# Completion counting for the embedding gathers: the first chunk's gathers and the later chunks' gathers, with every wait on them

A Trainium2 kernel in raw Bass, reviewed for correctness before it was run.

## The reference

~~~python
import numpy as np
import jax
import jax.numpy as jnp
def _softmax(x, axis=-1):
    return jax.nn.softmax(x, axis=axis)
def _gelu(x):
    return jax.nn.gelu(x, approximate=True)
def _silu(x):
    return jax.nn.silu(x)
def _sigmoid(x):
    return jax.nn.sigmoid(x)
def _layernorm(x, axis=-1, eps=1e-05):
    m = jnp.mean(x, axis=axis, keepdims=True)
    v = jnp.var(x, axis=axis, keepdims=True)
    return (x - m) / jnp.sqrt(v + eps)
def _scatter_add(tgt, idx, src, axis=0):
    return tgt.at[idx].add(src)
def _segment_sum(src, seg, n):
    return jax.ops.segment_sum(src, seg, n)
kernel_name = 'mk_dlrm_tower_d1_rec_r8_0ae9fb'
def setup_inputs(seed: int=0):
    np.random.seed(seed)
    _w = jnp.asarray
    def _rec_inputs():
        import jax
        import jax.numpy as jnp
        _tk = jax.random.key(seed)
        dense_ctx = jax.random.normal(jax.random.fold_in(_tk, 190), (1024, 16), jnp.float32)
        ids = jnp.stack([jax.random.randint(jax.random.fold_in(_tk, 200 + f), (1024,), 0, v, jnp.int32) for f, v in enumerate([12500, 12500, 1000, 1000, 12500, 1250, 125000, 1250, 1250, 12500, 1250, 125000, 125000, 1000, 12500, 1250, 1000, 12500, 1000, 1250, 12500, 125000, 1000, 1000, 125000, 1250, 125000, 125000, 1000, 12500, 12500, 12500, 1000, 125000, 12500, 1000, 12500, 12500, 12500])], axis=1)
        tbl_0 = 0.05 * jax.random.normal(jax.random.fold_in(_tk, 500 + 0), (12500, 16), jnp.float32)
        tbl_1 = 0.05 * jax.random.normal(jax.random.fold_in(_tk, 500 + 1), (12500, 16), jnp.float32)
        tbl_2 = 0.05 * jax.random.normal(jax.random.fold_in(_tk, 500 + 2), (1000, 16), jnp.float32)
        tbl_3 = 0.05 * jax.random.normal(jax.random.fold_in(_tk, 500 + 3), (1000, 16), jnp.float32)
        tbl_4 = 0.05 * jax.random.normal(jax.random.fold_in(_tk, 500 + 4), (12500, 16), jnp.float32)
        tbl_5 = 0.05 * jax.random.normal(jax.random.fold_in(_tk, 500 + 5), (1250, 16), jnp.float32)
        tbl_6 = 0.05 * jax.random.normal(jax.random.fold_in(_tk, 500 + 6), (125000, 16), jnp.float32)
        tbl_7 = 0.05 * jax.random.normal(jax.random.fold_in(_tk, 500 + 7), (1250, 16), jnp.float32)
        tbl_8 = 0.05 * jax.random.normal(jax.random.fold_in(_tk, 500 + 8), (1250, 16), jnp.float32)
        tbl_9 = 0.05 * jax.random.normal(jax.random.fold_in(_tk, 500 + 9), (12500, 16), jnp.float32)
        tbl_10 = 0.05 * jax.random.normal(jax.random.fold_in(_tk, 500 + 10), (1250, 16), jnp.float32)
        tbl_11 = 0.05 * jax.random.normal(jax.random.fold_in(_tk, 500 + 11), (125000, 16), jnp.float32)
        tbl_12 = 0.05 * jax.random.normal(jax.random.fold_in(_tk, 500 + 12), (125000, 16), jnp.float32)
        tbl_13 = 0.05 * jax.random.normal(jax.random.fold_in(_tk, 500 + 13), (1000, 16), jnp.float32)
        tbl_14 = 0.05 * jax.random.normal(jax.random.fold_in(_tk, 500 + 14), (12500, 16), jnp.float32)
        tbl_15 = 0.05 * jax.random.normal(jax.random.fold_in(_tk, 500 + 15), (1250, 16), jnp.float32)
        tbl_16 = 0.05 * jax.random.normal(jax.random.fold_in(_tk, 500 + 16), (1000, 16), jnp.float32)
        tbl_17 = 0.05 * jax.random.normal(jax.random.fold_in(_tk, 500 + 17), (12500, 16), jnp.float32)
        tbl_18 = 0.05 * jax.random.normal(jax.random.fold_in(_tk, 500 + 18), (1000, 16), jnp.float32)
        tbl_19 = 0.05 * jax.random.normal(jax.random.fold_in(_tk, 500 + 19), (1250, 16), jnp.float32)
        tbl_20 = 0.05 * jax.random.normal(jax.random.fold_in(_tk, 500 + 20), (12500, 16), jnp.float32)
        tbl_21 = 0.05 * jax.random.normal(jax.random.fold_in(_tk, 500 + 21), (125000, 16), jnp.float32)
        tbl_22 = 0.05 * jax.random.normal(jax.random.fold_in(_tk, 500 + 22), (1000, 16), jnp.float32)
        tbl_23 = 0.05 * jax.random.normal(jax.random.fold_in(_tk, 500 + 23), (1000, 16), jnp.float32)
        tbl_24 = 0.05 * jax.random.normal(jax.random.fold_in(_tk, 500 + 24), (125000, 16), jnp.float32)
        tbl_25 = 0.05 * jax.random.normal(jax.random.fold_in(_tk, 500 + 25), (1250, 16), jnp.float32)
        tbl_26 = 0.05 * jax.random.normal(jax.random.fold_in(_tk, 500 + 26), (125000, 16), jnp.float32)
        tbl_27 = 0.05 * jax.random.normal(jax.random.fold_in(_tk, 500 + 27), (125000, 16), jnp.float32)
        tbl_28 = 0.05 * jax.random.normal(jax.random.fold_in(_tk, 500 + 28), (1000, 16), jnp.float32)
        tbl_29 = 0.05 * jax.random.normal(jax.random.fold_in(_tk, 500 + 29), (12500, 16), jnp.float32)
        tbl_30 = 0.05 * jax.random.normal(jax.random.fold_in(_tk, 500 + 30), (12500, 16), jnp.float32)
        tbl_31 = 0.05 * jax.random.normal(jax.random.fold_in(_tk, 500 + 31), (12500, 16), jnp.float32)
        tbl_32 = 0.05 * jax.random.normal(jax.random.fold_in(_tk, 500 + 32), (1000, 16), jnp.float32)
        tbl_33 = 0.05 * jax.random.normal(jax.random.fold_in(_tk, 500 + 33), (125000, 16), jnp.float32)
        tbl_34 = 0.05 * jax.random.normal(jax.random.fold_in(_tk, 500 + 34), (12500, 16), jnp.float32)
        tbl_35 = 0.05 * jax.random.normal(jax.random.fold_in(_tk, 500 + 35), (1000, 16), jnp.float32)
        tbl_36 = 0.05 * jax.random.normal(jax.random.fold_in(_tk, 500 + 36), (12500, 16), jnp.float32)
        tbl_37 = 0.05 * jax.random.normal(jax.random.fold_in(_tk, 500 + 37), (12500, 16), jnp.float32)
        tbl_38 = 0.05 * jax.random.normal(jax.random.fold_in(_tk, 500 + 38), (12500, 16), jnp.float32)
        _rk = jax.random.fold_in(_tk, 7)
        W_top1 = 0.05 * jax.random.normal(jax.random.fold_in(_tk, 801), (400, 512), jnp.float32)
        W_top2 = 0.0441942 * jax.random.normal(jax.random.fold_in(_tk, 802), (512, 256), jnp.float32)
        W_top3 = 0.0625 * jax.random.normal(jax.random.fold_in(_tk, 803), (256, 1), jnp.float32)
        b_top1 = jnp.zeros((512,), jnp.float32)
        b_top2 = jnp.zeros((256,), jnp.float32)
        return (dense_ctx, ids, tbl_0, tbl_1, tbl_2, tbl_3, tbl_4, tbl_5, tbl_6, tbl_7, tbl_8, tbl_9, tbl_10, tbl_11, tbl_12, tbl_13, tbl_14, tbl_15, tbl_16, tbl_17, tbl_18, tbl_19, tbl_20, tbl_21, tbl_22, tbl_23, tbl_24, tbl_25, tbl_26, tbl_27, tbl_28, tbl_29, tbl_30, tbl_31, tbl_32, tbl_33, tbl_34, tbl_35, tbl_36, tbl_37, tbl_38, W_top1, b_top1, W_top2, b_top2, W_top3)
    dense_ctx, ids, tbl_0, tbl_1, tbl_2, tbl_3, tbl_4, tbl_5, tbl_6, tbl_7, tbl_8, tbl_9, tbl_10, tbl_11, tbl_12, tbl_13, tbl_14, tbl_15, tbl_16, tbl_17, tbl_18, tbl_19, tbl_20, tbl_21, tbl_22, tbl_23, tbl_24, tbl_25, tbl_26, tbl_27, tbl_28, tbl_29, tbl_30, tbl_31, tbl_32, tbl_33, tbl_34, tbl_35, tbl_36, tbl_37, tbl_38, W_top1, b_top1, W_top2, b_top2, W_top3 = _rec_inputs()
    def _L0_rec_setup():
        import jax, jax.numpy as jnp
        import numpy as np
        B, F0, D = (512, 39, 16)
        CIN = [128, 128, 128]
        def _cin_layer(X0, Xi, W, b):
            H = W.shape[0]
            F0_, Fi = (X0.shape[1], Xi.shape[1])
            Wr = W.reshape(H, F0_, Fi)
            return jnp.einsum('hjk,bjd,bkd->bhd', Wr, X0, Xi) + b[None, :, None]
        key = jax.random.key(seed)
        ks = jax.random.split(key, 4)
        x = jax.random.normal(ks[0], (B, F0, D), dtype=jnp.float32)
        fields = [F0] + CIN
        inp = {'embedded_features': x}
        for i in range(len(CIN)):
            cin = F0 * fields[i]
            cout = fields[i + 1]
            kw = jax.random.fold_in(ks[1], i)
            inp[f'W{i}'] = jax.random.normal(kw, (cout, cin), dtype=jnp.float32) / np.sqrt(cin)
            inp[f'b{i}'] = jnp.zeros((cout,), dtype=jnp.float32)
        return inp
    _L0_rec_all = _L0_rec_setup()
    _L0_rec_in = {k: v for k, v in _L0_rec_all.items() if k in ('W0', 'b0', 'W1', 'b1', 'W2', 'b2')}
    del _L0_rec_all
    return {'dense_ctx': dense_ctx, 'ids': ids, 'tbl_0': tbl_0, 'tbl_1': tbl_1, 'tbl_2': tbl_2, 'tbl_3': tbl_3, 'tbl_4': tbl_4, 'tbl_5': tbl_5, 'tbl_6': tbl_6, 'tbl_7': tbl_7, 'tbl_8': tbl_8, 'tbl_9': tbl_9, 'tbl_10': tbl_10, 'tbl_11': tbl_11, 'tbl_12': tbl_12, 'tbl_13': tbl_13, 'tbl_14': tbl_14, 'tbl_15': tbl_15, 'tbl_16': tbl_16, 'tbl_17': tbl_17, 'tbl_18': tbl_18, 'tbl_19': tbl_19, 'tbl_20': tbl_20, 'tbl_21': tbl_21, 'tbl_22': tbl_22, 'tbl_23': tbl_23, 'tbl_24': tbl_24, 'tbl_25': tbl_25, 'tbl_26': tbl_26, 'tbl_27': tbl_27, 'tbl_28': tbl_28, 'tbl_29': tbl_29, 'tbl_30': tbl_30, 'tbl_31': tbl_31, 'tbl_32': tbl_32, 'tbl_33': tbl_33, 'tbl_34': tbl_34, 'tbl_35': tbl_35, 'tbl_36': tbl_36, 'tbl_37': tbl_37, 'tbl_38': tbl_38, 'W_top1': W_top1, 'b_top1': b_top1, 'W_top2': W_top2, 'b_top2': b_top2, 'W_top3': W_top3, 'L0_rec_W0': _L0_rec_in['W0'], 'L0_rec_b0': _L0_rec_in['b0'], 'L0_rec_W1': _L0_rec_in['W1'], 'L0_rec_b1': _L0_rec_in['b1'], 'L0_rec_W2': _L0_rec_in['W2'], 'L0_rec_b2': _L0_rec_in['b2']}
def reference(dense_ctx, ids, tbl_0, tbl_1, tbl_2, tbl_3, tbl_4, tbl_5, tbl_6, tbl_7, tbl_8, tbl_9, tbl_10, tbl_11, tbl_12, tbl_13, tbl_14, tbl_15, tbl_16, tbl_17, tbl_18, tbl_19, tbl_20, tbl_21, tbl_22, tbl_23, tbl_24, tbl_25, tbl_26, tbl_27, tbl_28, tbl_29, tbl_30, tbl_31, tbl_32, tbl_33, tbl_34, tbl_35, tbl_36, tbl_37, tbl_38, W_top1, b_top1, W_top2, b_top2, W_top3, L0_rec_W0, L0_rec_b0, L0_rec_W1, L0_rec_b1, L0_rec_W2, L0_rec_b2):
    import jax
    import jax.numpy as jnp
    def _L0_rec_ref(embedded_features, W0, b0, W1, b1, W2, b2):
        import jax, jax.numpy as jnp
        import numpy as np
        B, F0, D = (512, 39, 16)
        CIN = [128, 128, 128]
        def _cin_layer(X0, Xi, W, b):
            H = W.shape[0]
            F0_, Fi = (X0.shape[1], Xi.shape[1])
            Wr = W.reshape(H, F0_, Fi)
            return jnp.einsum('hjk,bjd,bkd->bhd', Wr, X0, Xi) + b[None, :, None]
        X0 = embedded_features
        Ws = [(W0, b0), (W1, b1), (W2, b2)]
        Xi = X0
        res = []
        for W, b in Ws:
            Xi = _cin_layer(X0, Xi, W, b)
            res.append(Xi.sum(axis=2))
        return jnp.concatenate(res, axis=1)
    e = jnp.stack([tbl_0[ids[:, 0]], tbl_1[ids[:, 1]], tbl_2[ids[:, 2]], tbl_3[ids[:, 3]], tbl_4[ids[:, 4]], tbl_5[ids[:, 5]], tbl_6[ids[:, 6]], tbl_7[ids[:, 7]], tbl_8[ids[:, 8]], tbl_9[ids[:, 9]], tbl_10[ids[:, 10]], tbl_11[ids[:, 11]], tbl_12[ids[:, 12]], tbl_13[ids[:, 13]], tbl_14[ids[:, 14]], tbl_15[ids[:, 15]], tbl_16[ids[:, 16]], tbl_17[ids[:, 17]], tbl_18[ids[:, 18]], tbl_19[ids[:, 19]], tbl_20[ids[:, 20]], tbl_21[ids[:, 21]], tbl_22[ids[:, 22]], tbl_23[ids[:, 23]], tbl_24[ids[:, 24]], tbl_25[ids[:, 25]], tbl_26[ids[:, 26]], tbl_27[ids[:, 27]], tbl_28[ids[:, 28]], tbl_29[ids[:, 29]], tbl_30[ids[:, 30]], tbl_31[ids[:, 31]], tbl_32[ids[:, 32]], tbl_33[ids[:, 33]], tbl_34[ids[:, 34]], tbl_35[ids[:, 35]], tbl_36[ids[:, 36]], tbl_37[ids[:, 37]], tbl_38[ids[:, 38]]], axis=1)
    z = _L0_rec_ref(e, L0_rec_W0, L0_rec_b0, L0_rec_W1, L0_rec_b1, L0_rec_W2, L0_rec_b2)
    z = z.reshape(z.shape[0], -1)
    h = jnp.concatenate([z, dense_ctx], axis=1)
    h = jnp.maximum(h @ W_top1 + b_top1, 0.0)
    h = jnp.maximum(h @ W_top2 + b_top2, 0.0)
    y = h @ W_top3
    return y
_drawn_inputs = setup_inputs
def setup_inputs(seed=0):
    import zlib
    import numpy as np
    out = dict(_drawn_inputs(seed))
    spreads = {'b_top1': (0.0, 0.1),
     'b_top2': (0.0, 0.1),
     'L0_rec_b0': (0.0, 0.1),
     'L0_rec_b1': (0.0, 0.1),
     'L0_rec_b2': (0.0, 0.1)}
    factors = {'tbl_0': 8.0,
     'tbl_1': 5.963,
     'tbl_2': 4.986,
     'tbl_3': 6.957,
     'tbl_4': 8.0,
     'tbl_5': 8.0,
     'tbl_6': 8.0,
     'tbl_7': 6.735,
     'tbl_8': 8.0,
     'tbl_9': 8.0,
     'tbl_10': 8.0,
     'tbl_11': 6.469,
     'tbl_12': 8.0,
     'tbl_13': 8.0,
     'tbl_14': 4.332,
     'tbl_15': 5.595,
     'tbl_16': 8.0,
     'tbl_17': 8.0,
     'tbl_18': 8.0,
     'tbl_19': 5.919,
     'tbl_20': 7.489,
     'tbl_21': 8.0,
     'tbl_22': 8.0,
     'tbl_23': 8.0,
     'tbl_24': 8.0,
     'tbl_25': 7.338,
     'tbl_26': 6.098,
     'tbl_27': 8.0,
     'tbl_28': 8.0,
     'tbl_29': 8.0,
     'tbl_30': 6.345,
     'tbl_31': 6.51,
     'tbl_32': 8.0,
     'tbl_33': 7.057,
     'tbl_34': 8.0,
     'tbl_35': 7.594,
     'tbl_36': 8.0,
     'tbl_37': 6.473,
     'tbl_38': 8.0,
     'L0_rec_W0': 3.251}
    for name, (base, spread) in spreads.items():
        noise = np.random.default_rng([zlib.crc32(name.encode()), seed]).standard_normal(out[name].shape)
        drawn = base * np.exp(spread * noise) if base else spread * noise
        out[name] = jnp.asarray(drawn.astype(out[name].dtype))
    for name, factor in factors.items():
        out[name] = (out[name] * factor).astype(out[name].dtype)
    return out
~~~

## The kernel before

This version failed with a semaphore race:

~~~text
SemaphoreRace: Activation (I-2357) waits for semaphore $125 gathered >= 624, which can be met by Pool (I-765) (incremented it to 16), Pool (I-768) (incremented it to 32), Pool (I-771) (incremented it to 48), Pool (I-774) (incremented it to 64), Pool (I-777) (incremented it to 80), Pool (I-780) (incremented it to 96), Pool (I-783) (incremented it to 112), Pool (I-786) (incremented it to 128), Pool (I-789) (incremented it to 144), Pool (I-792) (incremented it to 160), Pool (I-795) (incremented it to 176), Pool (I-798) (incremented it to 192), Pool (I-801) (incremented it to 208), Pool (I-804) (incremented it to 224), Pool (I-807) (incremented it to 240), Pool (I-810) (incremented it to 256), Pool (I-813) (incremented it to 272), Pool (I-816) (incremented it to 288), Pool (I-819) (incremented it to 304), Pool (I-822) (incremented it to 320), Pool (I-825) (incremented it to 336), Pool (I-828) (incremented it to 352), Pool (I-831) (incremented it to 368), Pool (I-834) (incremented it to 384), Pool (I-837) (incremented it to 400), Pool (I-840) (incremented it to 416), Pool (I-843) (incremented it to 432), Pool (I-846) (incremented it to 448), Pool (I-849) (incremented it to 464), Pool (I-852) (incremented it to 480), Pool (I-855) (incremented it to 496), Pool (I-858) (incremented it to [cut]
~~~

Parts that the change does not touch are left out, as marked.

~~~python
import concourse.bass as bass
from concourse import mybir
from contextlib import ExitStack
from collections import namedtuple
FIELDS, D, H = 39, 16, 128
P = 128
TABLES = FIELDS
def build_tower(nc, dense_ctx, ids, tables, W_top1, b_top1, W_top2, b_top2, W_top3, W0, b0, W1, b1, W2, b2, out):
    f32, f32r, i32 = mybir.dt.float32, mybir.dt.float32r, mybir.dt.int32
    ALU = mybir.AluOpType
    ACT = mybir.ActivationFunctionType
    AX = mybir.AxisListType
    BATCH = ids.shape[0]
    CHUNKS = BATCH // P
    COLS = D * P
    HALF = COLS // 2
    SHIFTS = FIELDS // 2 + 1
    WRAPPED = FIELDS + SHIFTS
    TURNED = max(WRAPPED, P // 2 + 1)
    PER_TILE = P // FIELDS
    PAIR_TILES = -(-SHIFTS // PER_TILE)
    SHIFTS_OF = [PER_TILE] * PAIR_TILES
    TILE_ROWS = PER_TILE * FIELDS
    ROWS_OF = [TILE_ROWS] * PAIR_TILES
    COPY_ROWS = FIELDS + PER_TILE * (PAIR_TILES - 1)
    BANK = 512
    GROUP = BANK // H
    GROUPS = -(-FIELDS // GROUP)
    TILES = 2 * PAIR_TILES
    TILE = [(half, t) for half in range(2) for t in range(PAIR_TILES)]
    SLOT_BEFORE = [16 * sum(SHIFTS_OF[TILE[k][1]] for k in range(i % 2, i, 2)) for i in range(TILES + 2)]
    RING = 4
    SAMPLES_PER_G = P // D
    G_GROUPS = P // SAMPLES_PER_G
    GCOLS = FIELDS + 1
    M1, M2 = W_top1.shape[1], W_top2.shape[1]
    DENSE = dense_ctx.shape[1]
    ACT_GROUPS = [(0, 2, 4, 5, 7, 9) for d in range(D)]
    WIDTH = [min(GROUP, FIELDS - GROUP * g) for g in range(GROUPS)]
    ACT_BEFORE = [[sum(WIDTH[h] for h in range(g) if h in ACT_GROUPS[d]) for g in range(GROUPS + 1)]
                  for d in range(D)]
    DVE_BEFORE = [[sum(WIDTH[:g]) - ACT_BEFORE[d][g] for g in range(GROUPS + 1)] for d in range(D)]
    TERMS = [ACT_BEFORE[d][GROUPS] + 2 for d in range(D)]
    SUM_AFTER = {1: (0,), 3: (1, 2), 6: (3,)}
    SUM_PARTS = 4
    SUM_WIDTH = H // SUM_PARTS
# ... lines 47 to 55 left out
    COPY_AT, CUR_FROM = (1, 5), 3
    X0T_AT, X0T_BANK = ((5, 0), (5, 2), (8, 9), (9, 9)), (1, 0, 1, 1)
    G_AT = ((2, 7), (3, 1), (3, 4), (3, 7), (4, 1), (4, 4), (4, 7), (5, 5), (5, 7), (5, 9), (6, 1), (6, 4), (6, 7),
            (7, 1), (7, 4), (7, 7))
    G_OUT_AT = [(d, g + 3) if g < 7 else (d + 1, g - 7) for d, g in G_AT]
# ... lines 61 to 64 left out
    DENSE_AT, DENSE_OUT_AT = (13, 9), (14, 3)
# ... lines 66 to 68 left out
    Y_AT, Y_OUT_AT = (2, 5), (2, 8)
    assert len(Z2_PLACES) == FIELDS
    Plan = namedtuple("Plan", "move_at x0t_at x0t_out_at first_made x1_hi_at x1_lo_at gathers index_slice")
    EVERY_STEP = Plan(move_at=(4, 2), x0t_at=X0T_AT, x0t_out_at=((5, 3), (5, 5), (9, 3), (10, 3)), first_made=7,
                      x1_hi_at={1: (6, 7), 0: (14, 7)}, x1_lo_at={1: (6, 9), 0: (15, 1)},
                      gathers=(3, 3, 2, 2, 0, 2, 4, 2, 3, 2, 3, 2, 3, 2, 4, 2), index_slice=5)
    FIRST_STEP = Plan(move_at=(5, 2), x0t_at=((6, 0), (6, 2), (9, 9), (10, 9)),
# ... lines 76 to 104 left out
    HI_AT = 7
    BLOCK_SLOTS = 4
# ... lines 107 to 112 left out
    QUARTERS = 4
    ctx = ExitStack()
    with ctx:
        def sb(name, shape, dt=f32):
            return ctx.enter_context(nc.sbuf_tensor(name, shape, dt))
        def sem(name):
            return ctx.enter_context(nc.semaphore(name))
# ... lines 120 to 135 left out
        own = sb("own", [P, SAMPLES_PER_G])
        ids_sb = sb("ids_sb", [P, CHUNKS, FIELDS], i32)
        idx = sb("idx", [P, FIELDS], i32)
        e_in = sb("e_in", [P, FIELDS, D])
        e_both = sb("e_both", [P, WRAPPED + FIELDS, D])
        e_mid = e_both[:, 0:WRAPPED, :]
        e_cur = e_both[:, WRAPPED:WRAPPED + FIELDS, :].rearrange("p f d -> p (f d)").rearrange(
            "p (d f) -> p d f", f=FIELDS)
# ... lines 144 to 168 left out
        ring = ctx.enter_context(nc.psum_tensor("ring", [P, RING, BANK], f32))
        l0_ps = ctx.enter_context(nc.psum_tensor("l0_ps", [P, HALF], f32))
        side = ctx.enter_context(nc.psum_tensor("side", [P, 2, BANK], f32))
        def pair_slot(chunk, i):
            s = i % 2
            return (pairs[:, s, :], pair_in[s],
                    loads(chunk, s) + SLOT_BEFORE[i] + 16 * SHIFTS_OF[TILE[i][1]])
        def loads(chunk, s):
            turned = sum(16 * SHIFTS_OF[TILE[i][1]] for i in range(PAIR_TILES + 1) if i % 2 == s)
            return SLOT_BEFORE[TILES + s] * chunk - turned
        triples = terms[:, :, :, :, :].rearrange("p x a t b -> p (x a t b)")
        HALF_D = D // 2
        x = 0
        spread = []
        for n in (TILE_ROWS, COPY_ROWS * PER_TILE, TILE_ROWS, TILE_ROWS):
            spread.append(triples[:, x:x + n * HALF_D].rearrange("p (r d) -> p r d", d=HALF_D))
            x += n * HALF_D
        rep_rows, tile_rows = (spread[0], spread[2]), (spread[1], spread[3])
        def in_threes(first, count, step, half):
            one = e_both[:, first:first + count, HALF_D * half:HALF_D * (half + 1)]
            return bass.AP(tensor=one.tensor, offset=one.offset,
                           ap=[one.ap[0], [D, count], [step * D, PER_TILE], [1, HALF_D]])
        def threes(rows):
            return rows.rearrange("p (f n) d -> p f n d", n=PER_TILE)
        y_dram = out.rearrange("(c p) o -> p (c o)", p=P)
        y_last = out[(CHUNKS - 1) * P:CHUNKS * P, :].rearrange("b o -> o b")
        x0_dram = nc.dram_tensor("x0_scratch", [D, P, FIELDS], f32, kind="Internal").ap()
        x2_dram = nc.dram_tensor("x2_scratch", [D, P, H], f32, kind="Internal").ap()
        w0_in, w2_in, ids_in, dense_in, small_in, top_in = (
            sem(n) for n in ("w0_in", "w2_in", "ids_in", "dense_in", "small_in", "top_in"))
        w1_in = [sem(f"w1_in{i}") for i in range(-(-GROUPS // W1_PIECE))]
        consts_made, zeroed, own_made, e_cleared = (
            sem("consts_made"), sem("zeroed"), sem("own_made"), sem("e_cleared"))
        dense_cleared = sem("dense_cleared")
        bias_ps = sem("bias_ps")
        bias_sums, v_made = sem("bias_sums"), sem("v_made")
        setup_ps, setup_hi, setup_lo = sem("setup_ps"), sem("setup_hi"), sem("setup_lo")
        w2_ps, w2_ready = sem("w2_ps"), sem("w2_ready")
        idx_ready, gathered, e_mid_ready, e_cur_ready = (
            sem("idx_ready"), sem("gathered"), sem("e_mid_ready"), sem("e_cur_ready"))
        x0t_ps, x0t_ready, x0_out, xb_in = sem("x0t_ps"), sem("x0t_ready"), sem("x0_out"), sem("xb_in")
        rep_in = sem("rep_in")
        pair_in = [sem(f"pair_in{s}") for s in range(2)]
        first_ps, rep_made = sem("first_ps"), sem("rep_made")
        rep_spread, tiles_spread = sem("rep_spread"), sem("tiles_spread")
        pair_made, pair_hi, pair_lo, pair_used = sem("pair_made"), sem("pair_hi"), sem("pair_lo"), sem("pair_used")
        x1_hi_ready, x1_lo_ready, z0_summed, z0_ready = (
            sem("x1_hi_ready"), sem("x1_lo_ready"), sem("z0_summed"), sem("z0_ready"))
        y_group, act_group, dve_unit = sem("y_group"), sem("act_group"), sem("dve_unit")
        x2_done = sem("x2_done")
        x2_out = [sem(f"x2_out{i}") for i in range(2)]
        x2_in = sem("x2_in")
        dense_ps, dense_ready = sem("dense_ps"), sem("dense_ready")
        block_made, g_ps, g_ready = sem("block_made"), sem("g_ps"), sem("g_ready")
        z2_ps, z2_ready, h1_ps, h1_ready, h2_ps, h2_ready, y_ps, y_ready, y_out = (
            sem(n) for n in ("z2_ps", "z2_ready", "h1_ps", "h1_ready", "h2_ps", "h2_ready", "y_ps", "y_ready",
                             "y_out"))
        h1_part = sem("h1_part")
        h1_even, h1_odd, h2_even, h2_odd = sem("h1_even"), sem("h1_odd"), sem("h2_even"), sem("h2_odd")
        LAST_G_BANKS = 3
        def last_g_bank(r):
            if r % LAST_G_BANKS == LAST_G_BANKS - 1:
                return side[:, 1, 0:SAMPLES_PER_G * GCOLS]
            x = r % LAST_G_BANKS * BANK
            return l0_ps[:, x:x + SAMPLES_PER_G * GCOLS]
        block = ctx.enter_context(nc.Block())
        def by_group(ap):
            return ap.rearrange("p (g b) -> p b g", b=SAMPLES_PER_G)
        def scale_of(j, d):
            return e_mid[:, j, d:d + 1] if d < CUR_FROM else e_cur[:, d, j:j + 1]
        def twos(ap):
            return ap.rearrange("p (a b) -> p a b", b=2)
        def term(d, t):
            return terms[:, d % 2, :, t, :]
        def after(eng, semaphore, count):
            if not isinstance(count, int) or count > 0:
                eng.wait_ge(semaphore, count)
        def steps(eng, first, step, tail, unrolled=False):
            first()
            step(0, 0, layer1=True, following=True, previous=False, mlp=False, gathers=True)
            step(1, 1, layer1=True, following=True, previous=True, mlp=False, gathers=True)
            if unrolled:
                for c in range(2, CHUNKS - 2):
                    step(c, c % 2, layer1=True, following=True, previous=True, mlp=True, gathers=True)
            else:
                with eng.Fori(2, CHUNKS - 3, 2) as c:
# ... lines 255 to 261 left out
        FIRST_TILES = PAIR_TILES + 1
        REP_PS = [2, PAIR_TILES + 3]
# ... lines 264 to 272 left out
        SETUP_V = -(-PAIR_TILES // 4)
        SETUP = SETUP_V + SETUP_W1
# ... lines 275 to 281 left out
        def _(sp):
            sp.dma_start(ids_sb[:, :, :], ids.rearrange("(c p) f -> p c f", p=P)).then_inc(ids_in, 16)
            sp.dma_start(w0_raw, W0).then_inc(w0_in, 16)
            for i, loaded in enumerate(w1_in):
# ... lines 286 to 353 left out
                    rep(c + 1, 0)
                    for i in range(PAIR_TILES):
                        pair_tile(c + 1, i)
                        if i in X2_WRITES:
                            x2_write(c, X2_WRITES[i])
                    rep(c + 1, 1)
                    pair_tile(c + 1, PAIR_TILES)
                if layer1 and not following:
                    after(sp, x0_out, 16 * CHUNKS)
                    after(sp, block_made, G_GROUPS * c)
                    sp.dma_start(xb[:, :, :], x0_dram.rearrange("d (b g) f -> (d b) g f", g=G_GROUPS)
                                 ).then_inc(xb_in, 16)
                    for q in range(QUARTERS):
                        if q == QUARTERS - 1:
                            after(sp, dense_ps, c)
                            sp.dma_start(dense_raw[:, :], dense_ctx[c * P:(c + 1) * P, :]).then_inc(dense_in, 16)
                        x2_write(c, q)
                        if q == 0:
                            after(sp, g_ps, G_GROUPS * c)
                        after(sp, x2_out[q % 2], 32 * c + 16 * (q // 2 + 1))
                        n = D // QUARTERS
                        sp.dma_start(x2_r[q * n * SAMPLES_PER_G:(q + 1) * n * SAMPLES_PER_G, :, :],
                                     x2_dram[q * n:(q + 1) * n, :, :].rearrange("d (b g) h -> (d b) g h", g=G_GROUPS)
                                     ).then_inc(x2_in, 16)
            def tail():
                sp.wait_ge(y_ready, CHUNKS - 1)
                with nc.allow_non_contiguous_dma(reason="a thousand words off the partitions"):
                    sp.dma_start(y_dram[:, 0:CHUNKS - 1], y_sb[:, 0:CHUNKS - 1]).then_inc(y_out, 16)
                sp.wait_ge(y_ready, CHUNKS)
                sp.dma_start(y_last, y_row).then_inc(y_out, 16)
            def first():
                sp.wait_ge(setup_ps, SETUP)
                sp.dma_start(w12_raw, W2).then_inc(w2_in, 16)
                sp.wait_ge(x0t_ready, 4)
            steps(sp, first, step, tail, unrolled=True)
            sp.wait_ge(y_out, 32)
            for i in range(2):
                sp.wait_ge(x2_out[i], 32 * CHUNKS)
            sp.wait_ge(x0_out, 16 * CHUNKS)
        @block.gpsimd
        def _(pool):
            def gather(dst, indices, f):
                nc.gpsimd.indirect_dma_start(
                    dst[:, f, :], None, tables[f], bass.IndirectOffsetOnAxis(ap=indices[:, f:f + 1], axis=0)
                ).then_inc(gathered, 16)
            nc.gpsimd.memset(ident[:, :], 0.0).then_inc(zeroed, 1)
            pool.wait_ge(zeroed, 1)
            nc.gpsimd.affine_select(out=ident[:, :], in_=ident[:, :], compare_op=ALU.not_equal, fill=1.0, base=0,
                                    pattern=[[-1, P]], channel_multiplier=1).then_inc(consts_made, 1)
            pool.wait_ge(ids_in, 16)
            for f in range(FIELDS):
                gather(e_mid, ids_sb[:, 0, :], f)
            def first():
                for f in range(FIELDS - late(0)):
                    gather(e_in, ids_sb[:, 1, :], f)
            def step(c, odd, layer1, following, previous, mlp, gathers):
                def next_index():
                    pool.wait_ge(gathered, 16 * FIELDS * (c + 2))
                    nc.gpsimd.tensor_copy(idx[:, :], ids_sb[:, c + 2, :]).then_inc(idx_ready, 1)
                    pool.wait_ge(idx_ready, c + 1)
                    pool.wait_ge(e_mid_ready, c + 2)
                def multiply_pairs(chunk, i):
                    half, t = TILE[i]
                    n = TILES * chunk + i
                    rows = ROWS_OF[t]
                    products, loaded, count = pair_slot(chunk, i)
                    if isinstance(chunk, int) and chunk == 0 and i == PAIR_TILES + 1:
                        pool.wait_ge(pair_made, n)
                    if isinstance(chunk, int) and chunk == 0:
                        pool.wait_ge(rep_made, 4)
                    else:
                        after(pool, rep_in, 16 * PER_TILE * (2 * chunk + half - 1))
                    after(pool, loaded, count)
                    nc.gpsimd.tensor_tensor(products[0:rows, :], x0_rep[0:rows, :], products[0:rows, :],
                                            ALU.mult).then_inc(pair_made, 1)
                def lower_pairs(chunk, i):
                    n = TILES * chunk + i
                    rows = ROWS_OF[TILE[i][1]]
                    if isinstance(chunk, int) and chunk == 0 and i == PAIR_TILES + 1:
                        pool.wait_ge(pair_lo, n)
                    after(pool, pair_hi, n + 1)
                    after(pool, pair_used, n - 1)
                    nc.gpsimd.tensor_tensor(pairs_lo[0:rows, i % 2, :], pair_slot(chunk, i)[0][0:rows, :],
                                            pairs_hi[0:rows, i % 2, :].bitcast(f32),
                                            ALU.subtract).then_inc(pair_lo, 1)
                def make_block(g):
                    n = G_GROUPS * (c - 1) + g
                    if g == 0:
                        after(pool, xb_in, 16 * c)
                        pool.wait_ge(own_made, 3)
                    after(pool, g_ps, n - min(g, BLOCK_SLOTS - 1))
                    shape = [P, FIELDS, SAMPLES_PER_G]
                    nc.gpsimd.tensor_tensor(
                        blocks[:, g % BLOCK_SLOTS, 0:FIELDS, :],
                        xb[:, g, :].unsqueeze(2).to_broadcast(shape),
                        own[:, :].unsqueeze(1).to_broadcast(shape), ALU.mult).then_inc(block_made, 1)
                for d in range(D):
                    made = tile_made(c, d, layer1, following) if layer1 else None
                    if made:
                        multiply_pairs(*made)
                    begin, counts = plan(c).index_slice, plan(c).gathers
                    if following and d < begin:
                        done = FIELDS - late(c) + sum(counts[:d])
                        for f in range(done, done + counts[d]):
                            gather(e_in, ids_sb[:, 1, :] if plan(c) is FIRST_STEP else idx, f)
                    if gathers and d == begin - 1:
                        next_index()
                    if gathers and d >= begin:
                        done = sum(counts[begin:d])
                        for f in range(done, done + counts[d]):
                            gather(e_in, idx, f)
                    if previous:
                        for r in range(G_GROUPS):
                            if G_AT[r][0] == d + 1:
                                make_block(r)
                    if layer1 and d == Z0_ADD_SLICE:
                        pool.wait_ge(z0_summed, 2 * (c + 1))
                        nc.gpsimd.tensor_tensor(z0[:, odd, :], z0_part[:, :], z0[:, odd, :],
                                                ALU.add).then_inc(z0_ready, 1)
                    if made:
                        lower_pairs(*made)
            def tail():
                pass
            steps(pool, first, step, tail)
        @block.scalar
        def _(act):
            def w1_upper(q):
                batch = w1_batch(q)
                n = piece_width(q)
                act.wait_ge(setup_ps, batch + 1)
                nc.scalar.activation(w1_hi[:, BANK * q:BANK * q + n], ring[:, batch % RING, 0:n],
                                     ACT.Copy).then_inc(setup_hi, 1)
            for q in range(W1_FIRST):
                w1_upper(q)
            for q in range(SETUP_V):
                batch = v_batch(q)
                act.wait_ge(setup_ps, batch + 1)
                for i, t in enumerate(range(4 * q, min(4 * q + 4, PAIR_TILES))):
                    rows = ROWS_OF[t]
                    last = nc.scalar.activation(v_hi[0:rows, t, :], ring[0:rows, batch % RING, i * H:(i + 1) * H],
                                                ACT.Copy)
                last.then_inc(setup_hi, 1)
            for q in range(W1_FIRST, GROUPS):
                w1_upper(q)
            def x1_half(chunk, half):
                after(act, pair_used, PAIR_TILES * (2 * chunk + half + 1))
                after(act, y_group, GROUPS * (D * (chunk - 1) + D // 2 * (half + 1)))
                nc.scalar.activation(x1_hi[:, half * HALF:(half + 1) * HALF], l0_ps[:, :], ACT.Identity,
                                     bias=b0_col[:, 0:1]).then_inc(x1_hi_ready, 1)
            def pair_upper(chunk, i):
                n = TILES * chunk + i
                rows = ROWS_OF[TILE[i][1]]
                after(act, pair_made, n + 1)
                after(act, pair_used, n - 1)
                nc.scalar.activation(pairs_hi[0:rows, i % 2, :], pair_slot(chunk, i)[0][0:rows, :],
                                     ACT.Copy).then_inc(pair_hi, 1)
            def step(c, odd, layer1, following, previous, mlp, gathers):
                def move_x0():
                    after(act, gathered, 16 * FIELDS * (c + 2))
                    after(act, x0t_ps, 4 * (c + 1))
                    after(act, e_cur_ready, c + 1)
                    act.wait_ge(dve_unit, summed(c, CUR_FROM, 0))
                    nc.scalar.activation(e_mid[:, 0:FIELDS, :], e_in[:, :, :], ACT.Copy)
                    nc.scalar.activation(e_mid[:, FIELDS:WRAPPED, :], e_in[:, 0:WRAPPED - FIELDS, :],
                                         ACT.Copy).then_inc(e_mid_ready, 1)
                def copy_x0():
                    after(act, dve_unit, summed(c, 0, 0))
                    after(act, x0_out, 16 * c)
                    nc.scalar.activation(e_cur, e_mid[:, 0:FIELDS, :].rearrange("p f d -> p d f"),
                                         ACT.Copy).then_inc(e_cur_ready, 1)
                def evacuate_g(chunk, g):
                    after(act, g_ps, G_GROUPS * chunk + g + 1)
                    after(act, y_ps, chunk)
                    nc.scalar.activation(
                        g_t[:, :, g * SAMPLES_PER_G:(g + 1) * SAMPLES_PER_G],
                        side[:, g % 2, 0:SAMPLES_PER_G * GCOLS].rearrange("p (j b) -> p j b", j=GCOLS),
                        ACT.Copy).then_inc(g_ready, 1)
                def evacuate_x0t(q):
                    after(act, x0t_ps, 4 * (c + 1) + q + 1)
                    for s in range(2):
                        after(act, pair_in[s], loads(c + 1, s))
                    after(act, rep_in, 16 * PER_TILE * 2 * c)
                    nc.scalar.activation(x0_t[:, q * BANK:(q + 1) * BANK], side[0:WRAPPED, X0T_BANK[q], :],
                                         ACT.Copy).then_inc(x0t_ready, 1)
                def side_work(d, g):
                    if following and layer1 and not previous and (d, g) in W2_OUT_AT:
                        q = W2_OUT_AT.index((d, g))
                        n = piece_width(q)
                        act.wait_ge(w2_ps, q + 1)
                        nc.scalar.activation(w2_t[:, BANK * q:BANK * q + n], side[:, q % 2, 0:n],
                                             ACT.Copy).then_inc(w2_ready, 1)
                    if previous and (d, g) in G_OUT_AT:
                        evacuate_g(c - 1, G_OUT_AT.index((d, g)))
                    if following and (d, g) in plan(c).x0t_out_at:
                        evacuate_x0t(plan(c).x0t_out_at.index((d, g)))
                    if previous and (d, g) == Z2_OUT_AT:
                        after(act, z2_ps, c)
                        nc.scalar.activation(z2_sb, side[:, 0, 0:P], ACT.Identity,
                                             bias=b2_sum[:, 0:1]).then_inc(z2_ready, 1)
                    if previous and (d, g) == DENSE_OUT_AT:
# ... lines 554 to 600 left out
                                                        ACT.Copy,
                                                        scale=scale_of(j, d))
                        last.then_inc(act_group, 1)
            def tail():
                act.wait_ge(h1_ps, CHUNKS - 1)
                for m in range(M1 // P):
                    last = nc.scalar.activation(h1_sb[:, m, :], side[:, 1, m * P:(m + 1) * P], ACT.Relu,
                                                bias=btop1[:, m:m + 1])
                last.then_inc(h1_ready, 1)
                act.wait_ge(h2_ps, CHUNKS - 1)
                for m in range(M2 // P):
                    last = nc.scalar.activation(
                        h2_sb[:, m, :].rearrange("p (b g) -> p b g", g=G_GROUPS),
                        by_group(side[:, 0, m * P:(m + 1) * P]), ACT.Relu, bias=btop2[:, m:m + 1])
                last.then_inc(h2_ready, 1)
                act.wait_ge(y_ps, CHUNKS - 1)
                nc.scalar.activation(y_sb[:, CHUNKS - 2:CHUNKS - 1], side[:, 1, 0:1], ACT.Copy).then_inc(y_ready, 1)
                act.wait_ge(dense_ps, CHUNKS)
                nc.scalar.activation(by_group(dense_t[0:DENSE, :]),
                                     side[0:DENSE, 1, 0:P].rearrange("p (b g) -> p b g", g=G_GROUPS),
                                     ACT.Copy).then_inc(dense_ready, 1)
                for r in range(G_GROUPS):
                    act.wait_ge(g_ps, G_GROUPS * (CHUNKS - 1) + r + 1)
                    nc.scalar.activation(g_t[:, :, r * SAMPLES_PER_G:(r + 1) * SAMPLES_PER_G],
                                         last_g_bank(r).rearrange("p (j b) -> p j b", j=GCOLS),
                                         ACT.Copy).then_inc(g_ready, 1)
                act.wait_ge(z2_ps, CHUNKS)
                nc.scalar.activation(z2_sb, side[:, 0, 0:P], ACT.Identity, bias=b2_sum[:, 0:1]).then_inc(z2_ready, 1)
                for m in range(0, M1 // P, 2):
                    act.wait_ge(h1_part, m + 1)
                    nc.scalar.activation(h1_sb[:, m, :], ring[:, m, 0:P], ACT.Relu,
                                         bias=btop1[:, m:m + 1]).then_inc(h1_even, 1)
                act.wait_ge(h2_ps, CHUNKS)
                nc.scalar.activation(h2_sb[:, 0, :].rearrange("p (b g) -> p b g", g=G_GROUPS),
                                     by_group(l0_ps[:, 0:P]), ACT.Relu, bias=btop2[:, 0:1]).then_inc(h2_even, 1)
                act.wait_ge(y_ps, CHUNKS)
                nc.scalar.activation(y_row, side[0:1, 1, 0:P], ACT.Copy).then_inc(y_ready, 1)
            act.wait_ge(small_in, 48)
            act.wait_ge(bias_sums, 3)
            act.wait_ge(top_in, 96)
            def first():
                act.wait_ge(gathered, 16 * FIELDS)
                act.wait_ge(e_cleared, 1)
                nc.scalar.activation(e_mid[:, FIELDS:WRAPPED, :], e_mid[:, 0:WRAPPED - FIELDS, :],
                                     ACT.Copy).then_inc(e_mid_ready, 1)
                act.wait_ge(e_mid_ready, 1)
                nc.scalar.activation(threes(tile_rows[0][:, 0:TILE_ROWS, :]), in_threes(0, FIELDS, 1, 0),
                                     ACT.Copy).then_inc(tiles_spread, 1)
                act.wait_ge(first_ps, 1)
                nc.scalar.activation(x0_rep[:, 0:BANK], ring[0:PER_TILE * FIELDS, 0, :], ACT.Copy).then_inc(rep_made, 1)
                for k in range(PAIR_TILES):
                    pair_upper(0, k)
                    if k == 3:
                        nc.scalar.activation(threes(rep_rows[1]), in_threes(0, FIELDS, 0, 1),
                                             ACT.Copy).then_inc(rep_spread, 1)
                    if k == 4:
                        nc.scalar.activation(threes(tile_rows[1]), in_threes(0, FIELDS, 1, 1),
                                             ACT.Copy).then_inc(tiles_spread, 1)
                    if k in (1, 2):
                        q = k + 1
                        act.wait_ge(x0t_ps, q + 1)
                        nc.scalar.activation(x0_t[:, q * BANK:(q + 1) * BANK], side[0:WRAPPED, q % 2, :],
                                             ACT.Copy).then_inc(x0t_ready, 3 if q == 2 else 1)
                act.wait_ge(first_ps, REP_PS[1])
                for x in range(2):
                    nc.scalar.activation(x0_rep[:, x * BANK:(x + 1) * BANK], ring[0:PER_TILE * FIELDS, x, :],
                                         ACT.Copy).then_inc(rep_made, 1)
                x1_half(0, 0)
                pair_upper(0, PAIR_TILES)
            steps(act, first, step, tail)
        @block.vector
        def _(dve):
            nc.vector.memset(e_both[:, WRAPPED:WRAPPED + FIELDS, :], 0.0).then_inc(e_cleared, 1)
            nc.vector.memset(dense_t[:, :], 0.0).then_inc(dense_cleared, 1)
            nc.vector.memset(wtop1[:, 3, :], 0.0).then_inc(dense_cleared, 1)
            dve.wait_ge(consts_made, 1)
            nc.vector.tensor_reduce(own[:, :], ident[:, :].rearrange("p (d b) -> p b d", d=D), AX.X,
                                    ALU.add).then_inc(own_made, 1)
            dve.wait_ge(own_made, 1)
            for i in range(BLOCK_SLOTS):
                last = nc.vector.tensor_copy(blocks[:, i, FIELDS, :], own[:, :])
            last.then_inc(own_made, 2)
            dve.wait_ge(w0_in, 16)
# ... lines 684 to 734 left out
            def step(c, odd, layer1, following, previous, mlp, gathers):
                def z0_half(half):
                    if half == 0:
                        after(dve, z0_ready, c)
                    else:
                        after(dve, h1_ps, c - 1)
                    dst = z0_part[:, :] if half == 0 else z0[:, odd, :]
                    nc.vector.tensor_reduce(
                        by_group(dst), l0_ps[:, :].rearrange("p (d b g) -> p b g d", b=SAMPLES_PER_G, g=G_GROUPS),
                        AX.X, ALU.add).then_inc(z0_summed, 1)
                def sum_terms(e, part):
# ... lines 746 to 785 left out
                            y = twos(ring[:, (GROUPS * d + g) % RING, i * H:(i + 1) * H])
                            acc = term(d, TERMS[d] - 2 + unit % 2)
                            if unit == 0:
                                nc.vector.scalar_tensor_tensor(out=acc, in0=y, scalar=scale_of(j, d),
                                                               in1=twos(b1_rows[:, :]), op0=ALU.mult,
                                                               op1=ALU.add).then_inc(dve_unit, 1)
                            elif unit == 1:
                                nc.vector.tensor_scalar(acc, y, scale_of(j, d), None,
                                                        ALU.mult).then_inc(dve_unit, 1)
                            else:
                                after(dve, dve_unit, summed(c, d, unit - 1))
                                nc.vector.scalar_tensor_tensor(out=acc, in0=y, scalar=scale_of(j, d),
                                                               in1=acc, op0=ALU.mult,
                                                               op1=ALU.add).then_inc(dve_unit, 1)
                            unit += 1
                        if d or previous:
                            for part in SUM_AFTER.get(g, ()):
                                sum_terms(d - 1, part)
                if previous and not layer1:
                    for part in range(SUM_PARTS):
                        sum_terms(-1, part)
            def tail():
                step(CHUNKS, 0, layer1=False, following=False, previous=True, mlp=True, gathers=False)
                shape = [P, FIELDS, SAMPLES_PER_G]
                dve.wait_ge(xb_in, 16 * CHUNKS)
                for r in range(G_GROUPS):
                    n = G_GROUPS * (CHUNKS - 1) + r
                    dve.wait_ge(g_ps, n - min(r, BLOCK_SLOTS - 1))
                    nc.vector.tensor_tensor(blocks[:, r % BLOCK_SLOTS, 0:FIELDS, :],
                                            xb[:, r, :].unsqueeze(2).to_broadcast(shape),
                                            own[:, :].unsqueeze(1).to_broadcast(shape),
                                            ALU.mult).then_inc(block_made, 1)
                for m in range(1, M1 // P, 2):
                    dve.wait_ge(h1_part, m + 1)
                    nc.vector.tensor_scalar(h1_sb[:, m, :], ring[:, m, 0:P], btop1[:, m:m + 1], 0.0,
                                            ALU.add, ALU.max).then_inc(h1_odd, 1)
                dve.wait_ge(h2_ps, CHUNKS)
                nc.vector.tensor_scalar(h2_sb[:, 1, :].rearrange("p (b g) -> p b g", g=G_GROUPS),
                                        by_group(l0_ps[:, BANK:BANK + P]), btop2[:, 1:2], 0.0,
                                        ALU.add, ALU.max).then_inc(h2_odd, 1)
            def first():
                dve.wait_ge(gathered, 16 * FIELDS)
                nc.vector.tensor_copy(threes(rep_rows[0]), in_threes(0, FIELDS, 0, 0)).then_inc(rep_spread, 1)
                dve.wait_ge(e_mid_ready, 1)
                nc.vector.tensor_copy(threes(tile_rows[0][:, TILE_ROWS:, :]),
                                      in_threes(FIELDS, COPY_ROWS - FIELDS, 1, 0)).then_inc(tiles_spread, 1)
                dve.wait_ge(first_ps, REP_PS[0])
                nc.vector.tensor_copy(x0_rep[:, BANK:HALF], ring[0:PER_TILE * FIELDS, 1, :]).then_inc(rep_made, 1)
                def product(k):
                    rows = ROWS_OF[TILE[k][1]]
                    dve.wait_ge(rep_made, 2 if k < PAIR_TILES else 4)
                    dve.wait_ge(first_ps, tile_ps(k))
                    nc.vector.tensor_tensor(pairs[0:rows, k % 2, :], x0_rep[0:rows, :], first_product(k),
                                            ALU.mult).then_inc(pair_made, 1)
                def lower(k):
                    rows = ROWS_OF[TILE[k][1]]
                    dve.wait_ge(pair_hi, k + 1)
                    after(dve, pair_used, k - 1)
                    nc.vector.tensor_tensor(pairs_lo[0:rows, k % 2, :], pairs[0:rows, k % 2, :],
                                            pairs_hi[0:rows, k % 2, :].bitcast(f32),
                                            ALU.subtract).then_inc(pair_lo, 1)
                product(0)
                product(1)
                for k in range(PAIR_TILES - 2):
                    lower(k)
                    product(k + 2)
                lower(PAIR_TILES - 2)
                lower(PAIR_TILES - 1)
                product(PAIR_TILES)
                x1_lower(0, 0)
                lower(PAIR_TILES)
            steps(dve, first, step, tail)
        @block.tensor
        def _(pe):
            pe.wait_ge(consts_made, 1)
            def bank_free(batch):
                after(pe, setup_lo, batch - RING + 1)
            def w1_turned(q):
                batch = w1_batch(q)
                bank_free(batch)
                if q % W1_PIECE == 0:
                    pe.wait_ge(w1_in[q // W1_PIECE], 16)
                for i, j in enumerate(range(GROUP * q, min(GROUP * (q + 1), FIELDS))):
# ... lines 869 to 1136 left out
_TABLES = [f"tbl_{f}" for f in range(TABLES)]
_INS = (["dense_ctx", "ids"] + _TABLES + ["W_top1", "b_top1", "W_top2", "b_top2", "W_top3"]
        + [f"L0_rec_{kind}{layer}" for layer in range(3) for kind in "Wb"])
def kernel(**inputs):
# ... lines 1141 to 1146 left out
    for name in _INS:
        a = _np.ascontiguousarray(inputs[name])
        arrays[f"in_{name}"] = a
        aps[name] = nc.dram_tensor(f"in_{name}", a.shape, _mybir.dt.from_np(a.dtype), kind="ExternalInput").ap()
    batch = arrays["in_ids"].shape[0]
    out = nc.dram_tensor("out_y", (batch, 1), _mybir.dt.float32, kind="ExternalOutput").ap()
# ... lines 1153 to 1157 left out
~~~

## The change

The first chunk's 39 embedding gathers go straight into `e_mid`, and the next chunk's gathers into `e_in` start right behind them so that Pool loses no time. The first chunk now gets its own completion semaphore, `first_gathered`, so that a wait for its 624 increments can be met only by those 39 DMAs. The semaphore `gathered` then counts only chunks 1 onward, and the waits in the Pool index refresh and the ScalarE move of `e_in` are lowered by one chunk to match.

~~~diff
--- before.py
+++ after.py
@@ -209,8 +209,9 @@
         x0t_ps, x0t_ready, x0_out, xb_in = sem("x0t_ps"), sem("x0t_ready"), sem("x0_out"), sem("xb_in")
         rep_in = sem("rep_in")
         pair_in = [sem(f"pair_in{s}") for s in range(2)]
         first_ps, rep_made = sem("first_ps"), sem("rep_made")
+        first_gathered = sem("first_gathered")
         rep_spread, tiles_spread = sem("rep_spread"), sem("tiles_spread")
         pair_made, pair_hi, pair_lo, pair_used = sem("pair_made"), sem("pair_hi"), sem("pair_lo"), sem("pair_used")
         x1_hi_ready, x1_lo_ready, z0_summed, z0_ready = (
             sem("x1_hi_ready"), sem("x1_lo_ready"), sem("z0_summed"), sem("z0_ready"))
@@ -391,25 +392,25 @@
                 sp.wait_ge(x2_out[i], 32 * CHUNKS)
             sp.wait_ge(x0_out, 16 * CHUNKS)
         @block.gpsimd
         def _(pool):
-            def gather(dst, indices, f):
+            def gather(dst, indices, f, done=gathered):
                 nc.gpsimd.indirect_dma_start(
                     dst[:, f, :], None, tables[f], bass.IndirectOffsetOnAxis(ap=indices[:, f:f + 1], axis=0)
-                ).then_inc(gathered, 16)
+                ).then_inc(done, 16)
             nc.gpsimd.memset(ident[:, :], 0.0).then_inc(zeroed, 1)
             pool.wait_ge(zeroed, 1)
             nc.gpsimd.affine_select(out=ident[:, :], in_=ident[:, :], compare_op=ALU.not_equal, fill=1.0, base=0,
                                     pattern=[[-1, P]], channel_multiplier=1).then_inc(consts_made, 1)
             pool.wait_ge(ids_in, 16)
             for f in range(FIELDS):
-                gather(e_mid, ids_sb[:, 0, :], f)
+                gather(e_mid, ids_sb[:, 0, :], f, first_gathered)
             def first():
                 for f in range(FIELDS - late(0)):
                     gather(e_in, ids_sb[:, 1, :], f)
             def step(c, odd, layer1, following, previous, mlp, gathers):
                 def next_index():
-                    pool.wait_ge(gathered, 16 * FIELDS * (c + 2))
+                    pool.wait_ge(gathered, 16 * FIELDS * (c + 1))
                     nc.gpsimd.tensor_copy(idx[:, :], ids_sb[:, c + 2, :]).then_inc(idx_ready, 1)
                     pool.wait_ge(idx_ready, c + 1)
                     pool.wait_ge(e_mid_ready, c + 2)
                 def multiply_pairs(chunk, i):
@@ -508,9 +509,9 @@
                 nc.scalar.activation(pairs_hi[0:rows, i % 2, :], pair_slot(chunk, i)[0][0:rows, :],
                                      ACT.Copy).then_inc(pair_hi, 1)
             def step(c, odd, layer1, following, previous, mlp, gathers):
                 def move_x0():
-                    after(act, gathered, 16 * FIELDS * (c + 2))
+                    after(act, gathered, 16 * FIELDS * (c + 1))
                     after(act, x0t_ps, 4 * (c + 1))
                     after(act, e_cur_ready, c + 1)
                     act.wait_ge(dve_unit, summed(c, CUR_FROM, 0))
                     nc.scalar.activation(e_mid[:, 0:FIELDS, :], e_in[:, :, :], ACT.Copy)
@@ -638,9 +639,9 @@
             act.wait_ge(small_in, 48)
             act.wait_ge(bias_sums, 3)
             act.wait_ge(top_in, 96)
             def first():
-                act.wait_ge(gathered, 16 * FIELDS)
+                act.wait_ge(first_gathered, 16 * FIELDS)
                 act.wait_ge(e_cleared, 1)
                 nc.scalar.activation(e_mid[:, FIELDS:WRAPPED, :], e_mid[:, 0:WRAPPED - FIELDS, :],
                                      ACT.Copy).then_inc(e_mid_ready, 1)
                 act.wait_ge(e_mid_ready, 1)
@@ -823,9 +824,9 @@
                 nc.vector.tensor_scalar(h2_sb[:, 1, :].rearrange("p (b g) -> p b g", g=G_GROUPS),
                                         by_group(l0_ps[:, BANK:BANK + P]), btop2[:, 1:2], 0.0,
                                         ALU.add, ALU.max).then_inc(h2_odd, 1)
             def first():
-                dve.wait_ge(gathered, 16 * FIELDS)
+                dve.wait_ge(first_gathered, 16 * FIELDS)
                 nc.vector.tensor_copy(threes(rep_rows[0]), in_threes(0, FIELDS, 0, 0)).then_inc(rep_spread, 1)
                 dve.wait_ge(e_mid_ready, 1)
                 nc.vector.tensor_copy(threes(tile_rows[0][:, TILE_ROWS:, :]),
                                       in_threes(FIELDS, COPY_ROWS - FIELDS, 1, 0)).then_inc(tiles_spread, 1)
~~~

## The check

The check is the build for the chip, then a run in the instruction-level simulator with its race detector on. The run must end, and the outputs must be finite and agree with the reference within bounds. The ways it can end:

A. it passes
B. a data race: two accesses to the same memory (SBUF, PSUM or DRAM) that nothing orders, a PSUM bank conflict among them
C. a semaphore race: a wait that different increments can meet, or an increment or clear that is not ordered with a wait and can change what the wait sees
D. deadlock or hang: instructions wait on each other for ever, whether the build finds the cycle, the simulator stops, or the run times out
E. NaN or inf turns up in an output or on the way
F. wrong values: finite, but they differ from the reference by more than the check allows
G. a read of memory that was never written or still holds another tile's data, or an access out of bounds
H. the build refuses the kernel: no space, an operand or instruction that the hardware rules do not allow, or a check of the builder such as low-precision accumulation
I. the chip stops the program with an error

## The review, before the run

**Old fault.** Pool issued 39 gathers into `e_mid`, then in `first()` another `FIELDS - late(0)` into `e_in`, all on `gathered` with no wait between them. ScalarE's wait for 624 could be filled partly by `e_in` gathers. The Trainium skill's page "DMA: Bandwidth & Descriptors" warns of this: DMAs sharing a semaphore can fill one another's count.

**first_gathered.** The only increments come from `gather(e_mid, ids_sb[:, 0, :], f, first_gathered)`, 39 × 16 = 624. Both waits (ScalarE `first`, VectorE `first`) ask for exactly 624, so every increment is needed and no other exists. Safe.

**gathered, totals.** Under `EVERY_STEP` the counts before slice 5 sum to 3+3+2+2+0 = 10. The rest sum to 29, and 10 + 29 = 39. Chunk 1 is split between `first()` and step 0. Chunk c+2 is split between the late slices of step c and the early slices of step c+1. After chunk c+1 the total is 624·(c+1), which is what `next_index` and `move_x0` now ask. With 8 chunks, step 6 has no `next_index`; `move_x0` asks 624·7, and seven chunks were counted. This needs `FIRST_STEP` to leave 29 gathers after its index slice; that line is not shown.

**gathered, can a later gather meet the wait?** Pool waits for 624·(c+1), copies `idx`, then does `pool.wait_ge(e_mid_ready, c + 2)`. ScalarE raises `e_mid_ready` to c+2 only at the end of `move_x0`, after its own wait on `gathered`. No gather for chunk c+2 can start before both waits pass.

**Buffers.**
- `e_in`: refilled only after `e_mid_ready` reaches c+2, so the move has finished reading it.
- `idx`: rewritten only after every gather that used it has landed. Chunks 0 and 1 read `ids_sb`, which nothing rewrites after `ids_in`.
- `e_mid` in chunk 0: ScalarE and VectorE wait on `first_gathered` directly. The wrapped rows are covered by `e_mid_ready`. `move_x0` also waits on `x0t_ps`, `e_cur_ready` and `dve_unit` before overwriting.
- `in_threes` reads to row 58 at most (57 − 1 + 2); `WRAPPED` is 59.
- The spread rows alias `terms` and need (117+171+117+117)·8 = 4176 columns. `terms` must hold two sets of 25 blocks of 128, so there is room. Layer terms are written only after `y_group`, which follows the first transposes on TensorE.

**Other startup semaphores, not reached before.**
- `rep_made >= 2`: one increment each from ScalarE and VectorE. ScalarE's next one follows seven `pair_upper` calls that need VectorE's products, so nothing else can fill the count.
- `pair_made` and `pair_lo` change owner from VectorE to Pool at tile 8, and Pool waits for `n` on both first.
- `loads(0, s)` = −192, so tile 8 asks 48, matching its three loads.
- `tiles_spread` is raised by ScalarE and VectorE in no fixed order. TensorE's wait is hidden; a wait for 1 would be a semaphore race, a wait for 2 is sound.

**Python and resources.** The default `done=gathered` is local to `gather`, so the integer `done` in `step` does not disturb it. One more semaphore fits: `gathered` is number 125 and about fifty follow, under 256.

**Numerics and shapes.** Nothing changes.

**Least trust.** The hidden SP and TensorE bodies. A leftover wait on `gathered` there with the old multiple would stall at the last chunk, or a wait for chunk 0 would now watch the wrong chunk. The visible design argues against it: the transposed data is `e_mid`, with `e_mid_ready` and the spread semaphores standing between. Everything after the old stop, including `FIRST_STEP`, also lacks evidence from that run.

A 0.68, B 0.07, C 0.10, D 0.07, E 0.01, F 0.03, G 0.02, H 0.01, I 0.01.

Forecast: A

## The result

The version failed with a data race.

~~~text
RaceCondition: Single-core race (core 0)
WRITE(pairs) without proper synchronization with prior op READ(pairs) which is DVE instruction #74, but this WRITE is only synchronized with DVE instructions through #72.
Prior Instruction I-6862 : DVE TensorTensor wait:S[pair_hi]>=1 out=[dt.float32r@pairs_lo_set:[[2048, 117], [1, 1024]]] in=[dt.float32@pairs_set:[[2048, 117], [1, 1024]], dt.float32@pairs_hi_set:[[2048, 117], [1, 1024]]] op=AluOpType.subtract  update:S[pair_lo]++1
Current Instruction I-6865 : DVE TensorTensor wait:S[first_ps]>=5 out=[dt.float32@pairs_set:[[2048, 117], [1, 1024]]] in=[dt.float32@x0_rep_set:[[1024, 117], [1, 1024]], dt.float32@ring_set+1024:[[2048, 117], [1, 1024]]] op=AluOpType.mult  update:S[pair_made]++1
~~~

## The repair

A later version passed the same check. Against the failing version:

~~~diff
--- before.py
+++ after.py
@@ -830,18 +830,19 @@
                 dve.wait_ge(e_mid_ready, 1)
                 nc.vector.tensor_copy(threes(tile_rows[0][:, TILE_ROWS:, :]),
                                       in_threes(FIELDS, COPY_ROWS - FIELDS, 1, 0)).then_inc(tiles_spread, 1)
                 dve.wait_ge(first_ps, REP_PS[0])
                 nc.vector.tensor_copy(x0_rep[:, BANK:HALF], ring[0:PER_TILE * FIELDS, 1, :]).then_inc(rep_made, 1)
                 def product(k):
                     rows = ROWS_OF[TILE[k][1]]
                     dve.wait_ge(rep_made, 2 if k < PAIR_TILES else 4)
                     dve.wait_ge(first_ps, tile_ps(k))
+                    after(dve, pair_lo, k - 1)
                     nc.vector.tensor_tensor(pairs[0:rows, k % 2, :], x0_rep[0:rows, :], first_product(k),
                                             ALU.mult).then_inc(pair_made, 1)
                 def lower(k):
                     rows = ROWS_OF[TILE[k][1]]
                     dve.wait_ge(pair_hi, k + 1)
                     after(dve, pair_used, k - 1)
                     nc.vector.tensor_tensor(pairs_lo[0:rows, k % 2, :], pairs[0:rows, k % 2, :],
                                             pairs_hi[0:rows, k % 2, :].bitcast(f32),
                                             ALU.subtract).then_inc(pair_lo, 1)
~~~

## Why

**The fault.** It lies in VectorE's `first()`, in lines the change does not touch. `product(k)` writes `pairs[0:rows, k % 2, :]`, and `lower(k)` reads the same slot. With two slots the loop runs:

`lower(k)`
`product(k + 2)`

So `product(k + 2)` overwrites the slot that `lower(k)`, one instruction earlier on the same engine, has just been told to read. `product` waits only on `rep_made` and `first_ps`. `lower` signals only `pair_lo`, and `product` never waits on that. For `product(2)`, the tool's message shows that nothing awaited by then proves that `lower(0)` has finished reading.

**The message.** The prior instruction waits for `pair_hi` >= 1. `lower(k)` waits for k + 1, so this is `lower(0)`. Its access to `pairs` has no offset and covers 1024 of 2048 columns. `HALF` is 1024, so this is slot 0. The current instruction is a multiply into the same slot, and the next product in code order is `product(2)`. It waits for `first_ps` >= 5; `tile_ps` is left out above, so that 5 cannot be recomputed.

The numbers agree with this. If consecutive VectorE instructions are numbered consecutively, `product(0)` is #72, `product(1)` #73, `lower(0)` #74 and `product(2)` #75. By `product(2)`, VectorE has seen `pair_hi` at 1. ScalarE raises that after `after(act, pair_made, n + 1)`, which is `product(0)` for tile 0. That proves completion only through #72, which is the tool's "only synchronized with DVE instructions through #72".

ScalarE's own read of slot 0 is not the trouble, because `lower(0)` waited for `pair_hi`.

**Why only now.** The same `product` and `lower` lines stand in the earlier version, whose run was reported first for the wait on `gathered`. In code order, VectorE reaches `product(2)` only after its `first_gathered` wait, so this run got past that wait. The repair leaves every `first_gathered` line as it is and passes, so the cure needed no change to those lines.

**The repair.** One line removes it: `after(dve, pair_lo, k - 1)` in `product`.
- `lower(k - 2)` makes increment number k − 1, so `product(2)` waits for 1, which `lower(0)` raises on completion.
- For k of 0 and 1 the count is at most 0 and `after` emits no wait.
- `PAIR_TILES` is 7, so `product(7)` waits for 6. `lower(5)`, the last reader of slot 1, raises that.
- Every awaited `lower` stands earlier in VectorE's own queue, so no cycle arises.
- Pool first raises `pair_lo` at tile 8, after `pool.wait_ge(pair_lo, n)`, so it cannot meet these counts.

This cures the fault rather than silencing the check, since the write now waits for the reader's completion. The existing `after(dve, pair_used, k - 1)` in `lower` is a different guard: in `lower` and `pair_upper`, `pair_used` paces the reuse of the `pairs_hi` and `pairs_lo` slots, not the rewrite of `pairs`.

**Not settled.** The run stopped at the first pair of instructions. Products 3 to 6 have the same shape, and whether each would be reported alone is not run. For `product(7)`, the left-out TensorE code might already supply an order.

## On a chip

The evidence shown does not settle this. The Trainium skill's page "VectorE: DVE Perf Modes" measures stale data for a read after a write on one engine without a semaphore; it gives no measurement for a write by one instruction after a read by an earlier one. By the code, both instructions are `tensor_tensor` operations on 4-byte elements, which that page limits to 1×, and they walk the same 1024 columns in the same order on an in-order queue, so an overtaking write looks unlikely and perhaps only the checker objects; not run.

## The review in hindsight

The review forecast a pass and gave B 0.07. It did look at the startup's pair products, but only as semaphore counts: "`pair_made` and `pair_lo` change owner from VectorE to Pool at tile 8, and Pool waits for `n` on both first." Its "**Buffers.**" list covers `e_in`, `idx`, `e_mid` and the spread rows; `pairs` is missing. So whether one engine's program order protects a two-slot buffer from its own next write was not examined.

The printed code was enough to show the gap in the printed waits, though the left-out TensorE code could have tied `first_ps` to `lower`. `product` writes slot `k % 2`, `lower` reads that slot, the loop sets `lower(k)` directly before `product(k + 2)`, and `product`'s two waits name `rep_made` and `first_ps`, neither of which `lower` raises. Neighbouring lines show that the kernel does guard same-engine dependences, for example `after(dve, dve_unit, summed(c, d, unit - 1))` before an accumulator is read again.

The part on the change itself was right: the `first_gathered` and `gathered` counts stayed unaltered in the version that passed. The remark that everything after the old stop "also lacks evidence from that run" pointed at the right region. B was still given no more than 0.07.

## What to carry to other kernels

When a change removes a failure that stopped the run early, treat all code behind the old stop as unchecked, even lines the change does not touch. For every buffer with rotating slots, list every reader of a slot and find the wait or explicit drain by which the next writer knows that each of them has completed; do this also when reader and writer run on one engine. A semaphore that the reader raises does not order the next write unless the writer waits on it, directly or through a chain of other waits.
